# A change to a kernel

A Trainium2 kernel in raw Bass. Each change is traced through the code before it is run; then its result is given, and at the end why.

## The inputs

From the reference program:

~~~python
kernel_name = 'mk_gps_d1_gnn_r8_9a852e'
~~~

The reference program's inputs, by name, type and shape:

~~~text
x: float32 [6250, 512]
src: int32 [100000]
dst: int32 [100000]
L0_gnn_W_self: float32 [512, 512]
L0_gnn_W_neigh: float32 [512, 512]
L0_gnn_bias: float32 [512]
L0_gnn_gamma: float32 [512]
L0_gnn_beta: float32 [512]
L0_mix_norm_gamma: float32 [512]
L0_mix_w_qkv: float32 [1536, 512]
L0_mix_w_out: float32 [512, 512]
L0_mix_out_gamma: float32 [512]
L0_ffn_Wg: float32 [512, 8]
L0_ffn_bg: float32 [8]
L0_ffn_W1: float32 [8, 512, 256]
L0_ffn_b1: float32 [8, 256]
L0_ffn_W2: float32 [8, 256, 512]
L0_ffn_b2: float32 [8, 512]
~~~

## The kernel

This version passes the check below. Parts that the changes do not touch are left out, as marked.

~~~python
# ... lines 1 to 5 stand in the diff
F32, F16, I32 = mybir.dt.float32, mybir.dt.float16, mybir.dt.int32
ALU = mybir.AluOpType
ACT = mybir.ActivationFunctionType
AX = mybir.AxisListType
MAX_ALL = bass.bass_isa.ReduceOp.max
P = 128
N_NODES, DIM = 6250, 512
N_EDGES = 100000
HEADS, HEAD_DIM = 8, 64
PAIRS = HEADS // 2
EXPERTS, HIDDEN = 8, 256
EPS = 1e-5
TILES = -(-N_NODES // P)
# ... lines 19 to 21 left out
KC = DIM // P
GROUP = 2
GROUPS = -(-N_EDGES // (GROUP * P)) + 1
G_PART = 98
G_BLOCKS = GROUPS // G_PART
ENTRIES = 441
EDGE_COLS = GROUP * (GROUPS + 1)
PER_CHUNK = ENTRIES // CHUNKS
PER_STEP = 8
RING = 3
XS = 2048.0
BIG = 1e30
X1W = 528
# ... lines 35 to 42 stand in the diff
        ctx.callback(self.clear)
    def clear(self):
        if self.named:
            self.nc.clear_and_free_semaphores(self.named)
            self.nc.all_engine_barrier()
    def sb(self, name, shape, dtype=F32):
        return self.ctx.enter_context(self.nc.sbuf_tensor(f"{self.stage}_{name}", shape, dtype))
    def ps(self, name, shape, dtype=F32):
        return self.ctx.enter_context(self.nc.psum_tensor(f"{self.stage}_{name}", shape, dtype))
    def sem(self, name):
        self.named.append(self.nc.alloc_semaphore(name=f"{self.stage}_{name}"))
        return self.named[-1]
    def sems(self, name, n):
        return [self.sem(f"{name}{i}") for i in range(n)]
def flat(ap):
    return ap.rearrange("p a b -> p (a b)")
def bcast(ap, n):
    return ap.unsqueeze(2).to_broadcast([ap.shape[0], ap.shape[1], n])
def wait_past(eng, sem, count):
    if not (isinstance(count, int) and count <= 0):
        eng.wait_ge(sem, count)
# ... lines 64 to 67 left out
def in_turn(eng, total, unroll, lag, body):
    for t in range(unroll):
        body(t, t)
    with eng.Fori(1, total // unroll) as c:
        for i in range(unroll):
            body(unroll * c + i, i)
    for t in range(total, total + lag):
        body(t, t % unroll)
def stage(total, t, lag):
    at = t - lag
    return at if not isinstance(t, int) or 0 <= at < total else None
def count_before(t, i):
    return t if i == 0 else t - 1
class Chain:
    def __init__(self, eng, sem, n, t):
        self.eng, self.sem, self.n, self.t, self.k = eng, sem, n, t, 0
    def __call__(self, ins):
        self.k += 1
        assert self.k <= self.n
        ins.then_inc(self.sem, 1)
        self.eng.wait_ge(self.sem, self.n * self.t + self.k)
def power_of_two(dve, link, out, biggest, one_over, tmp_i):
    link(dve.tensor_scalar(out, biggest, 1e-30, None, ALU.max))
# ... lines 91 to 96 stand in the diff
        x = m.sb("x", [P, CHUNK, DIM])
        xn = m.sb("xn", [P, CHUNK, DIM])
        halves = m.sb("halves", [P, CHUNK, 2, DIM], F16)
        stats = m.sb("stats", [P, CHUNK, 6])
# ... lines 101 to 112 left out
        wall = m.sb("wall", [P, 1])
        wscale = m.sb("wscale", [P, 1])
        wbits = m.sb("wbits", [P, 1], I32)
        unscale = m.sb("unscale", [P, 1])
# ... lines 117 to 129 stand in the diff
        oob = m.sb("oob", [P, (EXPERTS * BUCKET + P) // P], I32)
        psum_c = m.ps("psum_c", [P, 512])
        psum_e = [m.ps(f"psum_e{i}", [1, 512]) for i in range(3)]
        x_in, stored = m.sems("x_in", CHUNK), m.sems("stored", CHUNK)
        w_in, e_in, oob_st = m.sem("w_in"), m.sem("e_in"), m.sem("oob_st")
        x_free, stat_ok, mv_ok, veps_ok, sd_ok, inv_ok, scale_ok = (m.sem(s) for s in (
            "x_free", "stat_ok", "mv_ok", "veps_ok", "sd_ok", "inv_ok", "scale_ok"))
        hi_ok, lo_ok = m.sem("hi_ok"), m.sem("lo_ok")
        made, link_ok, wmax_ok, wall_ok = m.sem("made"), m.sem("link_ok"), m.sem("wmax_ok"), m.sem("wall_ok")
        split_ok, spare = m.sem("split_ok"), m.sem("spare")
        cnt_ok, prefix_ok, holds_ok, ent_ok = m.sem("cnt_ok"), m.sem("prefix_ok"), m.sem("holds_ok"), m.sem("ent_ok")
        var2_ok, sd2_ok = m.sem("var2_ok"), m.sem("sd2_ok")
        block = ctx.enter_context(nc.Block())
        @block.sync
        def _(sp):
# ... lines 145 to 168 left out
        def _(pool):
# ... lines 170 to 185 left out
            pool.affine_select(out=K.pad_bias[:, :], in_=K.pad_bias[:, :], compare_op=ALU.is_gt, fill=-BIG,
                               base=N_NODES, pattern=[[-P, TILES]], channel_multiplier=-1).then_inc(made, 1)
# ... lines 188 to 201 left out
        def _(act):
            def tiles(c):
                act.wait_ge(veps_ok, c + 1)
                act.activation(sd[:, :], veps[:, :], ACT.Sqrt).then_inc(sd_ok, 1)
                act.wait_ge(scale_ok, c + 1)
                for i in range(CHUNK):
                    wait_past(act, stored[i], 16 * c)
                    act.activation(xn[:, i, :], x[:, i, :], ACT.Identity, bias=shift[:, i:i + 1],
                                   scale=scale[:, i:i + 1]).then_inc(x_free, 1)
                    act.wait_ge(x_free, CHUNK * c + i + 1)
                    act.copy(halves[:, i, 0, :], xn[:, i, :]).then_inc(hi_ok, 1)
            chunks(act, tiles)
            act.wait_ge(var2_ok, 1)
            act.activation(sd_all[:, :], inv_all[:, :], ACT.Sqrt).then_inc(sd2_ok, 1)
        @block.tensor
        def _(pe):
            pe.wait_ge(made, 11)
            pe.wait_ge(cnt_ok, 1)
            pe.matmul(psum_c[0:G_PART, 0:G_BLOCKS], K.upper[0:G_PART, 0:G_PART], gcount[:, :], start=True, stop=True)
# ... lines 221 to 230 stand in the diff
            done = [0]
            def link(ins):
                done[0] += 1
                ins.then_inc(link_ok, 1)
                dve.wait_ge(link_ok, done[0])
            def edge_tables():
                dve.wait_ge(e_in, 48)
                dve.wait_ge(made, 11)
                link(dve.tensor_copy(K.dst[:, :], dst_i[:, :]))
                link(dve.memset(K.ent[:, :, :], 0))
# ... lines 241 to 273 stand in the diff
                    link(dve.tensor_scalar(wq[:, k, :], wq[:, k, :], gam[:, k:k + 1], None, ALU.mult))
                dve.tensor_reduce(wmax[:, :], flat(wq[:, :, :]), AX.X, ALU.max,
                                  apply_absolute_value=True).then_inc(wmax_ok, 1)
            def weights_split():
# ... lines 278 to 280 left out
                dve.scalar_tensor_tensor(out=flat(K.wq_lo[:, :, :]), in0=flat(wq[:, :, :]), scalar=wscale[:, :],
                                         in1=flat(K.wq_hi[:, :, :]), op0=ALU.mult, op1=ALU.subtract).then_inc(split_ok, 1)
# ... lines 283 to 321 left out
def aggregate(nc, K, D):
    with ExitStack() as ctx:
        m = Memory(nc, ctx, "aggregate")
        rows = m.sb("rows", [P, RING, GROUP, 2 * DIM], F16)
        picks = m.sb("picks", [P, RING, GROUP, P], F16)
        cols = m.sb("cols", [P, RING, GROUP], I32)
# ... lines 328 to 335 left out
        rq, pad_bias = m.sb("rq", [P, CHUNK]), m.sb("pad_bias", [P, CHUNK])
# ... lines 337 to 341 left out
        ag = [m.ps(f"ag{i}", [P, DIM]) for i in range(2)]
        dg = m.ps("dg", [P, 512])
# ... lines 344 to 346 left out
        gathered, col_ok, picks_ok, ag_ok, acc_ok = (m.sem(s) for s in (
            "gathered_x", "col_ok", "picks_ok", "ag_ok", "acc_ok"))
        g_in = K.g_in
        spare = m.sem("spare")
        xr_in, tp_ok, xt_ok = m.sem("xr_in"), m.sem("tp_ok"), m.sem("xt_ok")
# ... lines 352 to 356 left out
        block = ctx.enter_context(nc.Block())
        @block.sync
        def _(sp):
            def chunk(c):
                for i in range(CHUNK):
                    t = CHUNK * c + i
                    wait_past(sp, tp_ok, t)
                    sp.dma_start(flat(xrow[:, :, :]), D["table"][bass.ds(t * P, P), :]).then_inc(xr_in, 16)
                    if i > 0:
                        sp.wait_ge(q_done, t)
                        sp.dma_start(D["q"][bass.ds((t - 1) * P, P), :], flat(q[:, :, :])).then_inc(q_st, 16)
                sp.wait_ge(q_done, CHUNK * c + CHUNK)
                sp.dma_start(D["q"][bass.ds((CHUNK * c + CHUNK - 1) * P, P), :], flat(q[:, :, :])).then_inc(q_st, 16)
            chunks(sp, chunk)
            sp.wait_ge(q_st, 16 * TILES)
        @block.gpsimd
        def _(pool):
            pool.memset(vbuf[:, :, :, P:P + 1], 1.0).then_inc(ones_ok, 1)
            def chunk(c):
                for e in range(PER_CHUNK):
                    n, slot = PER_CHUNK * c + e, e % RING
                    group = pool.value_load(K.ent[0:1, 0, bass.ds(n, 1)], min_val=0, max_val=EDGE_COLS - GROUP)
                    wait_past(pool, ag_ok, n - RING + 1)
                    pool.tensor_copy(cols[:, slot, :], K.src[:, bass.ds(group, GROUP)]).then_inc(col_ok, 1)
                    pool.wait_ge(col_ok, n + 1)
                    pool.sem_inc(spare, 1)
                    for u in range(GROUP):
                        pool.indirect_dma_start(rows[:, slot, u, :], None, D["table"],
                                                bass.IndirectOffsetOnAxis(ap=cols[:, slot, u:u + 1], axis=0)
                                                ).then_inc(g_in[slot], 16)
            chunks(pool, chunk)
        @block.tensor
        def _(pe):
            def entry(c, e):
                n, slot = PER_CHUNK * c + e, e % RING
                pe.wait_ge(g_in[slot], 16 * GROUP * (PER_CHUNK // RING * c + e // RING + 1))
                pe.wait_ge(picks_ok, n + 1)
                wait_past(pe, acc_ok, n if e == 0 else n - 1)
                for u in range(GROUP):
                    for h in range(2):
                        pe.matmul(ag[e % 2][:, :], picks[:, slot, u, :], rows[:, slot, u, h * DIM:(h + 1) * DIM],
                                  start=(u == 0 and h == 0), stop=(u == GROUP - 1 and h == 1))
                for u in range(GROUP):
                    mm = pe.matmul(dg[:, e % 2:e % 2 + 1], picks[:, slot, u, :], K.ones16[:, :],
                                   start=(u == 0), stop=(u == GROUP - 1))
                mm.then_inc(ag_ok, 1)
# ... lines 403 to 490 left out
        def _(dve):
# ... lines 492 to 500 left out
            def take(c, e):
# ... lines 502 to 507 left out
                deg = K.deg[:, bass.ds(win, 1)]
                dve.tensor_tensor(deg, deg, dg[:, e % 2:e % 2 + 1], ALU.add).then_inc(acc_ok, 1)
                pick(c, e + 1) if e < PER_CHUNK - 1 else pick(c + 1, 0)
            def chunk(c):
# ... lines 512 to 543 left out
                for p in range(PAIRS):
                    ins = dve.tensor_scalar(diag[:, p, :], K.ident[:, :], m_new[:, p:p + 1], None, ALU.mult)
                ins.then_inc(diag_ok, 1)
# ... lines 547 to 549 left out
                for i in range(CHUNK):
                    dve.tensor_tensor(kbuf[:, i, :], kbuf[:, i, :], bank_b[:, :], ALU.subtract).then_inc(k_less, 1)
# ... lines 552 to 555 left out
                for p in range(PAIRS):
                    ins = dve.scalar_tensor_tensor(out=K.context[:, p, :], in0=K.context[:, p, :],
                                                   scalar=decay[:, p:p + 1], in1=ct[p // 2][:, p % 2, :],
                                                   op0=ALU.mult, op1=ALU.add)
# ... lines 560 to 565 stand in the diff
        w32 = m.sb("w32", [P, 2, KC, DIM])
        wo = m.sb("wo", [P, KC, DIM])
        wmax, wall, wscale = m.sb("wmax", [P, 1]), m.sb("wall", [P, 1]), m.sb("wscale", [P, 1])
        wbits = m.sb("wbits", [P, 1], I32)
# ... lines 570 to 574 left out
        w_in, o_in, v_in = m.sem("w_in"), m.sem("o_in"), m.sem("v_in")
        link_ok, wmax_ok, wall_ok = m.sem("link_ok"), m.sem("wmax_ok"), m.sem("wall_ok")
        heads_ok, tp_ok, heads_t_ok, c2_ok, c2_in = (m.sem(s) for s in ("heads_ok", "tp_ok", "heads_t_ok", "c2_ok", "c2_in"))
        block = ctx.enter_context(nc.Block())
        @block.sync
        def _(sp):
            sp.dma_start(w32[:, 0, :, :], D["w_self"]).then_inc(w_in, 16)
            sp.dma_start(w32[:, 1, :, :], D["w_neigh"]).then_inc(w_in, 16)
            sp.dma_start(wo[:, :, :], D["w_out"]).then_inc(o_in, 16)
            for i, name in enumerate(("bias", "gamma", "beta", "out_gamma")):
                sp.dma_start(K.vec[:, i, :], D[name].to_broadcast([P, DIM])).then_inc(v_in, 16)
            sp.dma_start(K.wg[:, :, :], D["w_gate"]).then_inc(v_in, 16)
            sp.dma_start(K.bg[:, :], D["b_gate"].to_broadcast([P, EXPERTS])).then_inc(v_in, 16)
            sp.wait_ge(v_in, 96)
        @block.gpsimd
        def _(pool):
            pool.wait_ge(wmax_ok, 1)
            pool.partition_all_reduce(wall[:, :], wmax[:, :], P, MAX_ALL).then_inc(wall_ok, 1)
        @block.tensor
        def _(pe):
            pe.wait_ge(heads_ok, 1)
            for p in range(PAIRS):
                mm = pe.transpose(tp[:, p, :], heads[:, p, :], K.ident[:, :])
            mm.then_inc(tp_ok, 1)
            pe.wait_ge(heads_t_ok, 1)
            pe.wait_ge(o_in, 16)
            for p in range(PAIRS):
                mm = pe.matmul(c2[p][:, :], heads_t[:, p, :], wo[:, p, :], start=True, stop=True)
            mm.then_inc(c2_ok, 1)
        @block.scalar
        def _(act):
            act.wait_ge(tp_ok, 1)
            act.copy(heads_t[:, :, :], tp[:, :, :]).then_inc(heads_t_ok, 1)
            act.wait_ge(c2_ok, 1)
            for p in range(PAIRS):
                act.copy(K.c2[:, p, :], c2[p][:, :]).then_inc(c2_in, 1)
        @block.vector
        def _(dve):
            done = [0]
            def link(ins):
                done[0] += 1
                ins.then_inc(link_ok, 1)
                dve.wait_ge(link_ok, done[0])
# ... lines 618 to 639 left out
def mix(nc, K, D):
    with ExitStack() as ctx:
# ... lines 642 to 654 left out
        place, slot_f = m.sb("place", [P, EXPERTS]), m.sb("slot_f", [P, 1])
        slots, ids = m.sb("slots", [P, 1], I32), m.sb("ids", [P, 1], I32)
        tpx, tpm = m.ps("tpx", [P, 2 * KC, P], F16), m.ps("tpm", [P, 2 * KC, P], F16)
        tpq, tpy = m.ps("tpq", [P, KC, P]), m.ps("tpy", [P, KC, P])
# ... lines 659 to 668 stand in the diff
        def _(sp):
            def load(t):
                wait_past(sp, S.tpx_ok, t)
                sp.dma_start(flat(xrow[:, :, :]), D["table"][bass.ds(t * P, P), :]).then_inc(S.xr_in, 16)
                wait_past(sp, S.tpq_ok, t)
                sp.dma_start(flat(qrow[:, :, :]), D["q"][bass.ds(t * P, P), :]).then_inc(S.q_in, 16)
            def body(t, i):
                if (a := stage(TILES, t, 0)) is not None:
                    load(a)
                if (a := stage(TILES, t, LAG_GO)) is not None:
                    wait_past(sp, S.sum_ok, a)
                    sp.dma_start(xres[:, :], D["x"][bass.ds(a * P, P), :]).then_inc(S.xres_in, 16)
                if (a := stage(TILES, t, LAG_TAIL)) is not None:
                    sp.wait_ge(S.hot_ok, a + 1)
# ... lines 683 to 686 left out
        def _(pool):
            def body(t, i):
# ... lines 689 to 704 left out
        def _(pe):
            def body(t, i):
                tile, go, tail = (stage(TILES, t, n) for n in (0, LAG_GO, LAG_TAIL))
                if tail is not None:
                    pe.wait_ge(S.y_ok, tail + 1)
                    wait_past(pe, S.y_t_ok, tail)
                    for k in range(KC):
                        mm = pe.transpose(tpy[:, k, :], y[:, (i - LAG_TAIL) % CHUNK, k, :], K.ident[:, :])
                    mm.then_inc(S.tpy_ok, 1)
                if tile is not None:
                    pe.wait_ge(S.xr_in, 16 * (tile + 1))
                    wait_past(pe, S.x_t_ok, tile)
                    for k in range(2 * KC):
                        mm = pe.transpose(tpx[:, k, :], xrow[:, k, :], K.ident16[:, :])
# ... lines 719 to 790 left out
        def _(dve):
# ... lines 792 to 794 left out
            def body(t, i):
# ... lines 796 to 819 left out
                if go is not None:
# ... lines 821 to 849 left out
                    dve.scalar_tensor_tensor(out=x1[:, n, DIM + 1:DIM + 2], in0=mv1[:, 0:1], scalar=-1.0,
                                             in1=x1[:, n, DIM:DIM + 1], op0=ALU.mult, op1=ALU.mult).then_inc(S.norm1_ok, 1)
                if tail is not None:
                    link = Chain(dve, S.chain_d, 4, tail)
                    dve.wait_ge(S.rank_ok, tail + 1)
                    wait_past(dve, S.ids_st, 16 * tail)
# ... lines 856 to 859 left out
                    dve.tensor_scalar(ids[:, :], K.node[:, :], 0.0, None, ALU.add)
                    link(dve.tensor_scalar(K.node[:, :], K.node[:, :], float(P), None, ALU.add))
                    dve.tensor_tensor(K.run[:, :], K.run[:, :], total, ALU.add).then_inc(S.slot_ok, 1)
                    dve.wait_ge(S.slot_ok, tail + 1)
# ... lines 864 to 870 stand in the diff
        b1, b2 = m.sb("b1", [P, 2, EXPERTS]), m.sb("b2", [P, EXPERTS, DIM])
        e_row, e_int = m.sb("e_row", [1, 6, EXPERTS]), m.sb("e_int", [1, EXPERTS], I32)
        t_in, t_val = m.sb("t_in", [1, XT, EXPERTS]), m.sb("t_val", [1, 2, XT, EXPERTS])
# ... lines 874 to 876 left out
        rows, out = m.sb("rows", [P, U, X1W]), m.sb("out", [P, U, DIM])
        y, y_t = m.sb("y", [P, 2, KC, P]), m.sb("y_t", [P, 2, KC, P])
        h, h_t, f = m.sb("h", [P, 2, HIDDEN]), m.sb("h_t", [P, 2, 2, P]), m.sb("f", [P, DIM])
        ex, score = m.sb("ex", [P, EXPERTS]), m.sb("score", [P, U])
        tpy = [m.ps(f"tpy{i}", [P, KC, P]) for i in range(2)]
# ... lines 882 to 890 stand in the diff
            return t // U + 1 if isinstance(t, int) else (t - i) // U + 1
        @block.sync
        def _(sp):
            sp.dma_start(w1[:, :, :, :], D["w1"]).then_inc(S.w_in, 16)
            sp.dma_start(w2[:, :, :, :], D["w2"]).then_inc(S.w_in, 16)
            sp.dma_start(b1[:, :, :], D["b1"]).then_inc(S.b_in, 16)
            sp.dma_start(flat(b2[:, :, :]), D["b2"].to_broadcast([P, EXPERTS * DIM])).then_inc(S.b_in, 16)
            sp.wait_ge(S.lots_ok, 1)
            def round_(c):
                for i in range(U):
                    t = U * c + i
                    at = sp.value_load(lots[0:1, 1, bass.ds(t, 1)], min_val=0, max_val=EXPERTS * BUCKET)
                    wait_past(sp, out_st[i], 16 * c)
                    sp.sem_inc(S.gone, 1)
# ... lines 905 to 909 left out
        def _(pool):
# ... lines 911 to 923 left out
            def scatter(t, j):
                pool.wait_ge(S.out_ok, t + 1)
                pool.sem_inc(S.spare, 1)
                pool.indirect_dma_start(D["out"], bass.IndirectOffsetOnAxis(ap=idx[:, j:j + 1], axis=0), out[:, j, :],
                                        None, bounds_check=ROWS - 1, oob_is_err=False).then_inc(out_st[j], 16)
# ... lines 929 to 931 left out
            for t in range(XT - 5, XT):
                scatter(t, t % U)
            for i in range(U):
                pool.wait_ge(out_st[i], 16 * (XT // U))
# ... lines 936 to 950 stand in the diff
                    for k in range(KC):
# ... lines 952 to 966 stand in the diff
                    for k in range(2):
                        mm = pe.matmul(fp[b][:, :], h_t[:, b, k, :], flat(w2[:, bass.ds(e, 1), k, :]), start=(k == 0),
                                       stop=(k == 1))
# ... lines 970 to 990 stand in the diff
                                   bias=rows[:, i, DIM + 1:DIM + 2], scale=rows[:, i, DIM:DIM + 1]).then_inc(S.y_ok, 1)
# ... lines 992 to 998 stand in the diff
            def link(ins):
                done[0] += 1
                ins.then_inc(S.link_ok, 1)
                dve.wait_ge(S.link_ok, done[0])
# ... lines 1003 to 1026 left out
            link(dve.tensor_tensor(t_sum[:, 0, :], t_sum[:, 0, :], K.pos[0:1, 0:XT], ALU.mult))
            link(dve.tensor_scalar(t_sum[:, 0, :], t_sum[:, 0, :], float(P), float(EXPERTS * BUCKET), ALU.mult, ALU.add))
            link(dve.tensor_tensor(lots[:, 1, :], t_sum[:, 0, :], t_sum[:, 1, :], ALU.add))
            dve.tensor_copy(lots[:, 0, :], t_sum[:, 2, :]).then_inc(S.lots_ok, 1)
# ... lines 1031 to 1041 stand in the diff
                    for k in range(2):
# ... lines 1043 to 1050 stand in the diff
                    dve.tensor_tensor(f[:, :], fp[b][:, :], flat(b2[:, bass.ds(e, 1), :]), ALU.add).then_inc(S.f_ok, 1)
                    dve.wait_ge(S.f_ok, a + 1)
                    if not (isinstance(a, int) and a < U):
# ... lines 1054 to 1082 stand in the diff
            K.c2, K.vec = m2.sb("c2", [P, PAIRS, DIM]), m2.sb("vec", [P, 4, DIM])
            K.wg, K.bg, K.falling = m2.sb("wg", [P, KC, EXPERTS]), m2.sb("bg", [P, EXPERTS]), m2.sb("falling", [P, EXPERTS])
            K.unscale = m2.sb("unscale", [P, 1])
            fold(nc, K, D)
# ... lines 1087 to 1089 left out
def lay_out(a):
    def rows(w):
# ... lines 1092 to 1095 left out
    src = np.zeros(edges, np.int32)
    src[:N_EDGES] = a["src"]
    dst = np.full(edges, -1, np.int32)
# ... lines 1099 to 1126 left out
    D = {k: nc.dram_tensor(f"in_{k}", v.shape, mybir.dt.from_np(v.dtype), kind="ExternalInput").ap()
         for k, v in arrays.items()}
    for k, s, d in (("table", (ROWS, 2 * DIM), F16), ("q", (ROWS, DIM), F32), ("perm", (EXPERTS * BUCKET + P, 1), I32),
                    ("x1", (ROWS, X1W), F32)):
        D[k] = nc.dram_tensor(f"dram_{k}", s, d, kind="Internal").ap()
# ... lines 1132 to 1135 left out
~~~

## The check

Each version is built for the chip and then run in the instruction-level simulator with its race detector on. The run must end, and the outputs must be finite and agree with the reference within bounds. A version can fail by a data race, a semaphore race, a deadlock, NaN or inf, wrong values, a read of memory that it has not written, or a refusal by the build. The simulator fills memory that was never written with NaN and refuses most reads of bytes that still belong to an earlier tile.

## Change 1, to the kernel above

~~~diff
--- before.py
+++ after.py
@@ -1,5 +1,4 @@
 from contextlib import ExitStack
-from types import SimpleNamespace
 import numpy as np
 import concourse.bass as bass
 import concourse.mybir as mybir
@@ -35,8 +34,11 @@
 BUCKET = ROWS
 XT = ROWS // P + EXPERTS - 1
 UNROLL = 8
+ROUNDS = 44
 assert CHUNKS * CHUNK == TILES and G_PART * G_BLOCKS == GROUPS and PER_CHUNK * CHUNKS == ENTRIES
 assert GROUPS + TILES - 1 <= ENTRIES
+class Names:
+    pass
 class Memory:
     def __init__(self, nc, ctx, stage):
         self.nc, self.ctx, self.stage, self.named = nc, ctx, stage, []
@@ -91,6 +93,24 @@
     link(dve.tensor_scalar(tmp_i, out.bitcast(I32), 0x7F800000, None, ALU.bitwise_and))
     link(dve.tensor_scalar(one_over, tmp_i.bitcast(F32), 2.0 ** -14, None, ALU.mult))
     link(dve.reciprocal(out, one_over))
+def entry_groups(dve, link, K, begun, holds):
+    for b in range(G_BLOCKS):
+        link(dve.tensor_scalar(begun[:, :], K.pos[0:G_PART, 0:ENTRIES], K.gstart[:, b:b + 1], None, ALU.is_ge))
+        ins = dve.scalar_tensor_tensor(out=holds[:, b, :], in0=K.pos[0:G_PART, 0:ENTRIES], scalar=K.gend[:, b:b + 1],
+                                       in1=begun[:, :], op0=ALU.is_lt, op1=ALU.mult)
+        if b < G_BLOCKS - 1:
+            link(ins)
+    return ins
+def entry_sums(pe, K, psum_e, holds):
+    for r in range(3):
+        for b in range(G_BLOCKS):
+            mm = pe.matmul(psum_e[r][:, 0:ENTRIES], K.lhs[:, r, b:b + 1], holds[:, b, :],
+                           start=(b == 0), stop=(b == G_BLOCKS - 1))
+    return mm
+def entry_values(dve, link, K, psum_e, wrow):
+    link(dve.tensor_scalar(K.ent[:, 0, 0:ENTRIES], psum_e[0][:, 0:ENTRIES], float(GROUPS), float(GROUP), ALU.add, ALU.mult))
+    link(dve.tensor_tensor(wrow[:, :], psum_e[2][:, 0:ENTRIES], K.pos[0:1, 0:ENTRIES], ALU.mult))
+    link(dve.tensor_tensor(K.ent[:, 1, 0:ENTRIES], psum_e[1][:, 0:ENTRIES], wrow[:, :], ALU.add))
 def normalize(nc, K, D):
     with ExitStack() as ctx:
         m = Memory(nc, ctx, "normalize")
@@ -117,13 +137,9 @@
         dst_i = m.sb("dst_i", [P, EDGE_COLS], I32)
         dst_g = m.sb("dst_g", [G_PART, G_BLOCKS, GROUP * P], I32)
         gwin = m.sb("gwin", [G_PART, 2, G_BLOCKS], I32)
-        gfirst = m.sb("gfirst", [G_PART, G_BLOCKS])
         gcount = m.sb("gcount", [G_PART, G_BLOCKS])
         glast = m.sb("glast", [G_PART, G_BLOCKS])
-        gstart = m.sb("gstart", [G_PART, G_BLOCKS])
-        gend = m.sb("gend", [G_PART, G_BLOCKS])
         before = m.sb("before", [G_PART, G_BLOCKS])
-        lhs = m.sb("lhs", [G_PART, 3, G_BLOCKS])
         begun = m.sb("begun", [G_PART, ENTRIES])
         holds = m.sb("holds", [G_PART, G_BLOCKS, ENTRIES])
         wrow = m.sb("wrow", [1, ENTRIES])
@@ -221,10 +237,7 @@
             pe.matmul(psum_c[0:G_PART, G_BLOCKS:2 * G_BLOCKS], K.ones[0:G_PART, 0:G_PART], gcount[:, :],
                       start=True, stop=True).then_inc(prefix_ok, 1)
             pe.wait_ge(holds_ok, 1)
-            for r in range(3):
-                for b in range(G_BLOCKS):
-                    mm = pe.matmul(psum_e[r][:, 0:ENTRIES], lhs[:, r, b:b + 1], holds[:, b, :],
-                                   start=(b == 0), stop=(b == G_BLOCKS - 1))
+            mm = entry_sums(pe, K, psum_e, holds)
             mm.then_inc(ent_ok, 1)
         @block.vector
         def _(dve):
@@ -241,33 +254,30 @@
                 link(dve.tensor_reduce(gwin[:, 0, :], dst_g[:, :, :], AX.X, ALU.min))
                 link(dve.tensor_reduce(gwin[:, 1, :], dst_g[:, :, :], AX.X, ALU.max))
                 link(dve.tensor_scalar(gwin[:, :, :], gwin[:, :, :], 7, None, ALU.arith_shift_right))
-                link(dve.tensor_copy(gfirst[:, :], gwin[:, 0, :]))
+                link(dve.tensor_copy(K.gfirst[:, :], gwin[:, 0, :]))
                 link(dve.tensor_copy(glast[:, :], gwin[:, 1, :]))
-                link(dve.tensor_tensor(gcount[:, :], glast[:, :], gfirst[:, :], ALU.subtract))
+                link(dve.tensor_tensor(gcount[:, :], glast[:, :], K.gfirst[:, :], ALU.subtract))
                 dve.tensor_scalar(gcount[:, :], gcount[:, :], 1.0, None, ALU.add).then_inc(cnt_ok, 1)
                 dve.wait_ge(prefix_ok, 1)
                 link(dve.memset(before[:, 0:1], 0.0))
                 for b in range(1, G_BLOCKS):
                     link(dve.tensor_tensor(before[:, b:b + 1], before[:, b - 1:b],
                                            psum_c[0:G_PART, G_BLOCKS + b - 1:G_BLOCKS + b], ALU.add))
-                link(dve.tensor_tensor(gstart[:, :], before[:, :], psum_c[0:G_PART, 0:G_BLOCKS], ALU.add))
-                link(dve.tensor_tensor(gend[:, :], gstart[:, :], gcount[:, :], ALU.add))
-                link(dve.tensor_copy(lhs[:, 0, :], K.part[0:G_PART, :]))
-                link(dve.tensor_tensor(lhs[:, 1, :], gfirst[:, :], gstart[:, :], ALU.subtract))
-                link(dve.memset(lhs[:, 2, :], 1.0))
-                for b in range(G_BLOCKS):
-                    link(dve.tensor_scalar(begun[:, :], K.pos[0:G_PART, 0:ENTRIES], gstart[:, b:b + 1], None, ALU.is_ge))
-                    ins = dve.scalar_tensor_tensor(out=holds[:, b, :], in0=K.pos[0:G_PART, 0:ENTRIES],
-                                                   scalar=gend[:, b:b + 1], in1=begun[:, :],
-                                                   op0=ALU.is_lt, op1=ALU.mult)
-                    if b < G_BLOCKS - 1:
-                        link(ins)
+                link(dve.tensor_tensor(K.gstart[:, :], before[:, :], psum_c[0:G_PART, 0:G_BLOCKS], ALU.add))
+                link(dve.tensor_tensor(K.gend[:, :], K.gstart[:, :], gcount[:, :], ALU.add))
+                link(dve.tensor_copy(K.lhs[:, 0, :], K.part[0:G_PART, :]))
+                link(dve.tensor_tensor(K.lhs[:, 1, :], K.gfirst[:, :], K.gstart[:, :], ALU.subtract))
+                link(dve.memset(K.lhs[:, 2, :], 1.0))
+                ins = entry_groups(dve, link, K, begun, holds)
                 ins.then_inc(holds_ok, 1)
                 dve.wait_ge(ent_ok, 1)
-                link(dve.tensor_scalar(K.ent[:, 0, 0:ENTRIES], psum_e[0][:, 0:ENTRIES], float(GROUPS), float(GROUP),
-                                       ALU.add, ALU.mult))
-                link(dve.tensor_tensor(wrow[:, :], psum_e[2][:, 0:ENTRIES], K.pos[0:1, 0:ENTRIES], ALU.mult))
-                link(dve.tensor_tensor(K.ent[:, 1, 0:ENTRIES], psum_e[1][:, 0:ENTRIES], wrow[:, :], ALU.add))
+                entry_values(dve, link, K, psum_e, wrow)
+                link(dve.tensor_tensor(before[:, 0:1], before[:, G_BLOCKS - 1:G_BLOCKS],
+                                       psum_c[0:G_PART, 2 * G_BLOCKS - 1:2 * G_BLOCKS], ALU.add))
+                link(dve.tensor_scalar(wrow[:, 0:ROUNDS], K.pos[0:1, 1:ROUNDS + 1], float(ENTRIES), before[0:1, 0:1],
+                                       ALU.mult, ALU.is_lt))
+                link(dve.tensor_reduce(glast[0:1, 0:1], wrow[:, 0:ROUNDS], AX.X, ALU.add))
+                link(dve.tensor_copy(K.rounds[:, :], glast[0:1, 0:1]))
             def weights_max():
                 dve.wait_ge(w_in, 32)
                 for k in range(KC):
@@ -560,6 +570,87 @@
                 ins.then_inc(ct_done, 1)
             pick(0, 0)
             chunks(dve, chunk)
+def next_round(nc, K, D):
+    with ExitStack() as ctx:
+        m = Memory(nc, ctx, "list")
+        begun, holds = m.sb("begun", [G_PART, ENTRIES]), m.sb("holds", [G_PART, G_BLOCKS, ENTRIES])
+        wrow = m.sb("wrow", [1, ENTRIES])
+        psum_e = [m.ps(f"psum_e{i}", [1, 512]) for i in range(3)]
+        link_ok, holds_ok, ent_ok = m.sem("link_ok"), m.sem("holds_ok"), m.sem("ent_ok")
+        block = ctx.enter_context(nc.Block())
+        @block.tensor
+        def _(pe):
+            pe.wait_ge(holds_ok, 1)
+            entry_sums(pe, K, psum_e, holds).then_inc(ent_ok, 1)
+        @block.vector
+        def _(dve):
+            done = [0]
+            def link(ins):
+                done[0] += 1
+                ins.then_inc(link_ok, 1)
+                dve.wait_ge(link_ok, done[0])
+            link(dve.tensor_scalar(K.gstart[:, :], K.gstart[:, :], -float(ENTRIES), None, ALU.add))
+            link(dve.tensor_scalar(K.gend[:, :], K.gend[:, :], -float(ENTRIES), None, ALU.add))
+            link(dve.tensor_tensor(K.lhs[:, 1, :], K.gfirst[:, :], K.gstart[:, :], ALU.subtract))
+            entry_groups(dve, link, K, begun, holds).then_inc(holds_ok, 1)
+            dve.wait_ge(ent_ok, 1)
+            entry_values(dve, link, K, psum_e, wrow)
+    with ExitStack() as ctx:
+        m = Memory(nc, ctx, "further")
+        rows, picks = m.sb("rows", [P, GROUP, 2 * DIM], F16), m.sb("picks", [P, GROUP, P], F16)
+        cols = m.sb("cols", [P, GROUP], I32)
+        ag, dg = m.ps("ag", [P, DIM]), m.ps("dg", [P, 512])
+        g_in, col_ok, picks_ok, ag_ok, acc_ok, spare = (m.sem(s) for s in (
+            "g_in", "col_ok", "picks_ok", "ag_ok", "acc_ok", "spare"))
+        block = ctx.enter_context(nc.Block())
+        @block.gpsimd
+        def _(pool):
+            def entry(n):
+                group = pool.value_load(K.ent[0:1, 0, bass.ds(n, 1)], min_val=0, max_val=EDGE_COLS - GROUP)
+                wait_past(pool, ag_ok, n)
+                pool.tensor_copy(cols[:, :], K.src[:, bass.ds(group, GROUP)]).then_inc(col_ok, 1)
+                pool.wait_ge(col_ok, n + 1)
+                pool.sem_inc(spare, 1)
+                for u in range(GROUP):
+                    pool.indirect_dma_start(rows[:, u, :], None, D["table"],
+                                            bass.IndirectOffsetOnAxis(ap=cols[:, u:u + 1], axis=0)).then_inc(g_in, 16)
+            entry(0)
+            with pool.Fori(1, ENTRIES) as n:
+                entry(n)
+        @block.tensor
+        def _(pe):
+            def entry(n):
+                pe.wait_ge(g_in, 16 * GROUP * (n + 1))
+                pe.wait_ge(picks_ok, n + 1)
+                wait_past(pe, acc_ok, n)
+                for u in range(GROUP):
+                    for h in range(2):
+                        pe.matmul(ag[:, :], picks[:, u, :], rows[:, u, h * DIM:(h + 1) * DIM],
+                                  start=(u == 0 and h == 0), stop=(u == GROUP - 1 and h == 1))
+                for u in range(GROUP):
+                    mm = pe.matmul(dg[:, 0:1], picks[:, u, :], K.ones16[:, :], start=(u == 0), stop=(u == GROUP - 1))
+                mm.then_inc(ag_ok, 1)
+            entry(0)
+            with pe.Fori(1, ENTRIES) as n:
+                entry(n)
+        @block.vector
+        def _(dve):
+            def entry(n):
+                col = dve.value_load(K.ent[0:1, 0, bass.ds(n, 1)], min_val=0, max_val=EDGE_COLS - GROUP)
+                win = dve.value_load(K.ent[0:1, 1, bass.ds(n, 1)], min_val=0, max_val=TILES - 1)
+                wait_past(dve, acc_ok, n)
+                for u in range(GROUP):
+                    ins = dve.tensor_scalar(picks[:, u, :], K.iota16[:, :], K.dst[:, bass.ds(col + u, 1)],
+                                            K.base[:, bass.ds(win, 1)], ALU.subtract, ALU.is_equal)
+                ins.then_inc(picks_ok, 1)
+                dve.wait_ge(ag_ok, n + 1)
+                acc = flat(K.acc[:, bass.ds(win, 1), :])
+                dve.tensor_tensor(acc, acc, ag[:, :], ALU.add)
+                deg = K.deg[:, bass.ds(win, 1)]
+                dve.tensor_tensor(deg, deg, dg[:, 0:1], ALU.add).then_inc(acc_ok, 1)
+            entry(0)
+            with dve.Fori(1, ENTRIES) as n:
+                entry(n)
 def fold(nc, K, D):
     with ExitStack() as ctx:
         m = Memory(nc, ctx, "fold")
@@ -659,10 +750,16 @@
         g, o = m.ps("g", [P, DIM]), m.ps("o", [P, DIM])
         small = m.ps("small", [P, 512])
         lg, rank, total = small[:, 0:8], small[:, 8:16], small[:, 16:24]
-        names = ("xr_in q_in xres_in tpx_ok tpq_ok tpm_ok x_t_ok q_t_ok m_t_ok mean_ok hi_ok lo_ok g_ok o_ok h_ok "
-                 "var_ok sd_ok norm_ok hn_ok hg_ok on_ok sum_ok x1_ok var1_ok sd1_ok norm1_ok y_ok tpy_ok y_t_ok lg_ok "
-                 "hot_ok rank_ok slot_ok chain_a chain_b chain_c chain_d x1_st spare ids_ok").split()
-        S = SimpleNamespace(ids_st=K.ids_st, **{s: m.sem(s) for s in names})
+        S = Names()
+        S.ids_st = K.ids_st
+        (S.xr_in, S.q_in, S.xres_in, S.tpx_ok, S.tpq_ok, S.tpm_ok, S.x_t_ok, S.q_t_ok, S.m_t_ok, S.mean_ok,
+         S.hi_ok, S.lo_ok, S.g_ok, S.o_ok, S.h_ok, S.var_ok, S.sd_ok, S.norm_ok, S.hn_ok, S.on_ok, S.sum_ok,
+         S.x1_ok, S.var1_ok, S.sd1_ok, S.norm1_ok, S.y_ok, S.tpy_ok, S.y_t_ok, S.lg_ok, S.hot_ok, S.rank_ok,
+         S.slot_ok, S.chain_a, S.chain_b, S.chain_c, S.chain_d, S.x1_st, S.spare, S.ids_ok) = (
+            m.sem(name) for name in (
+             "xr_in q_in xres_in tpx_ok tpq_ok tpm_ok x_t_ok q_t_ok m_t_ok mean_ok hi_ok lo_ok g_ok o_ok h_ok "
+             "var_ok sd_ok norm_ok hn_ok on_ok sum_ok x1_ok var1_ok sd1_ok norm1_ok y_ok tpy_ok y_t_ok lg_ok "
+             "hot_ok rank_ok slot_ok chain_a chain_b chain_c chain_d x1_st spare ids_ok").split())
         LAG_GO, LAG_TAIL = 1, 3
         block = ctx.enter_context(nc.Block())
         @block.sync
@@ -864,7 +961,7 @@
             in_turn(dve, TILES, CHUNK, LAG_TAIL, body)
 def experts(nc, K, D):
     U = UNROLL
-    LAGS = SimpleNamespace(y=0, ty=1, h=2, th=3, f=4)
+    LAG_Y, LAG_TY, LAG_H, LAG_TH, LAG_F = range(5)
     with ExitStack() as ctx:
         m = Memory(nc, ctx, "experts")
         w1, w2 = m.sb("w1", [P, EXPERTS, KC, HIDDEN]), m.sb("w2", [P, EXPERTS, 2, DIM])
@@ -882,9 +979,12 @@
         hp = [m.ps(f"hp{i}", [P, HIDDEN]) for i in range(2)]
         tph = [m.ps(f"tph{i}", [P, 2, P]) for i in range(2)]
         fp = [m.ps(f"fp{i}", [P, DIM]) for i in range(2)]
-        names = ("w_in b_in link_ok lots_ok cleared y_ok sum_ok score_ok tpy_ok y_t_ok hp_ok h_ok tph_ok h_t_ok fp_ok "
-                 "f_ok out_ok spare gone").split()
-        S = SimpleNamespace(**{s: m.sem(s) for s in names})
+        S = Names()
+        (S.w_in, S.b_in, S.link_ok, S.lots_ok, S.cleared, S.y_ok, S.sum_ok, S.score_ok, S.tpy_ok, S.y_t_ok,
+         S.hp_ok, S.h_ok, S.tph_ok, S.h_t_ok, S.fp_ok, S.f_ok, S.out_ok, S.spare, S.gone) = (
+            m.sem(name) for name in (
+             "w_in b_in link_ok lots_ok cleared y_ok sum_ok score_ok tpy_ok y_t_ok hp_ok h_ok tph_ok h_t_ok "
+             "fp_ok f_ok out_ok spare gone").split())
         idx_in, rows_in, out_st = m.sems("idx_in", U), K.rows_in, K.out_st
         block = ctx.enter_context(nc.Block())
         def turns(t, i):
@@ -936,15 +1036,15 @@
         @block.tensor
         def _(pe):
             def body(t, i):
-                if (a := stage(XT, t, LAGS.ty)) is not None:
-                    b = (i - LAGS.ty) % 2
+                if (a := stage(XT, t, LAG_TY)) is not None:
+                    b = (i - LAG_TY) % 2
                     pe.wait_ge(S.y_ok, a + 1)
                     wait_past(pe, S.y_t_ok, a - 1)
                     for k in range(KC):
                         mm = pe.transpose(tpy[b][:, k, :], y[:, b, k, :], K.ident[:, :])
                     mm.then_inc(S.tpy_ok, 1)
-                if (a := stage(XT, t, LAGS.h)) is not None:
-                    b = (i - LAGS.h) % 2
+                if (a := stage(XT, t, LAG_H)) is not None:
+                    b = (i - LAG_H) % 2
                     e = pe.value_load(lots[0:1, 0, bass.ds(a, 1)], min_val=0, max_val=EXPERTS - 1)
                     pe.wait_ge(S.y_t_ok, a + 1)
                     wait_past(pe, S.h_ok, a - 1)
@@ -952,15 +1052,15 @@
                         mm = pe.matmul(hp[b][:, :], y_t[:, b, k, :], flat(w1[:, bass.ds(e, 1), k, :]), start=(k == 0),
                                        stop=(k == KC - 1))
                     mm.then_inc(S.hp_ok, 1)
-                if (a := stage(XT, t, LAGS.th)) is not None:
-                    b = (i - LAGS.th) % 2
+                if (a := stage(XT, t, LAG_TH)) is not None:
+                    b = (i - LAG_TH) % 2
                     pe.wait_ge(S.h_ok, a + 1)
                     wait_past(pe, S.h_t_ok, a - 1)
                     for k in range(2):
                         mm = pe.transpose(tph[b][:, k, :], h[:, b, k * P:(k + 1) * P], K.ident[:, :])
                     mm.then_inc(S.tph_ok, 1)
-                if (a := stage(XT, t, LAGS.f)) is not None:
-                    b = (i - LAGS.f) % 2
+                if (a := stage(XT, t, LAG_F)) is not None:
+                    b = (i - LAG_F) % 2
                     e = pe.value_load(lots[0:1, 0, bass.ds(a, 1)], min_val=0, max_val=EXPERTS - 1)
                     pe.wait_ge(S.h_t_ok, a + 1)
                     wait_past(pe, S.f_ok, a - 1)
@@ -970,21 +1070,21 @@
                     mm.then_inc(S.fp_ok, 1)
             pe.wait_ge(S.w_in, 32)
             pe.wait_ge(S.lots_ok, 1)
-            in_turn(pe, XT, U, LAGS.f, body)
+            in_turn(pe, XT, U, LAG_F, body)
         @block.scalar
         def _(act):
             def body(t, i):
-                if (a := stage(XT, t, LAGS.ty)) is not None:
-                    b = (i - LAGS.ty) % 2
+                if (a := stage(XT, t, LAG_TY)) is not None:
+                    b = (i - LAG_TY) % 2
                     act.wait_ge(S.tpy_ok, a + 1)
                     wait_past(act, S.hp_ok, a - 1)
                     act.copy(y_t[:, b, :, :], tpy[b][:, :, :]).then_inc(S.y_t_ok, 1)
-                if (a := stage(XT, t, LAGS.h)) is not None:
-                    b = (i - LAGS.h) % 2
+                if (a := stage(XT, t, LAG_H)) is not None:
+                    b = (i - LAG_H) % 2
                     act.wait_ge(S.hp_ok, a + 1)
                     wait_past(act, S.tph_ok, a - 1)
                     act.copy(h[:, b, :], hp[b][:, :]).then_inc(S.h_ok, 1)
-                if (a := stage(XT, t, LAGS.y)) is not None:
+                if (a := stage(XT, t, LAG_Y)) is not None:
                     act.wait_ge(rows_in[i], 16 * turns(a, i))
                     wait_past(act, S.tpy_ok, a - 1)
                     act.activation(y[:, i % 2, :, :].rearrange("p a b -> p (a b)"), rows[:, i, 0:DIM], ACT.Identity,
@@ -992,7 +1092,7 @@
                     wait_past(act, S.score_ok, a)
                     act.activation(ex[:, :], rows[:, i, DIM + 2:DIM + 2 + EXPERTS], ACT.Exp,
                                    accum_out=score[:, i:i + 1]).then_inc(S.sum_ok, 1)
-            in_turn(act, XT, U, LAGS.f, body)
+            in_turn(act, XT, U, LAG_F, body)
         @block.vector
         def _(dve):
             done = [0]
@@ -1031,11 +1131,11 @@
             dve.wait_ge(S.lots_ok, 1)
             dve.wait_ge(S.b_in, 32)
             def body(t, i):
-                if (a := stage(XT, t, LAGS.y)) is not None:
+                if (a := stage(XT, t, LAG_Y)) is not None:
                     dve.wait_ge(S.sum_ok, a + 1)
                     dve.reciprocal(score[:, i:i + 1], score[:, i:i + 1]).then_inc(S.score_ok, 1)
-                if (a := stage(XT, t, LAGS.th)) is not None:
-                    b = (i - LAGS.th) % 2
+                if (a := stage(XT, t, LAG_TH)) is not None:
+                    b = (i - LAG_TH) % 2
                     e = dve.value_load(lots[0:1, 0, bass.ds(a, 1)], min_val=0, max_val=EXPERTS - 1)
                     dve.wait_ge(S.tph_ok, a + 1)
                     wait_past(dve, S.fp_ok, a - 1)
@@ -1043,8 +1143,8 @@
                         ins = dve.tensor_scalar(h_t[:, b, k, :], tph[b][:, k, :], b1[:, k, bass.ds(e, 1)], 0.0,
                                                 ALU.add, ALU.max)
                     ins.then_inc(S.h_t_ok, 1)
-                if (a := stage(XT, t, LAGS.f)) is not None:
-                    b, j = (i - LAGS.f) % 2, (i - LAGS.f) % U
+                if (a := stage(XT, t, LAG_F)) is not None:
+                    b, j = (i - LAG_F) % 2, (i - LAG_F) % U
                     e = dve.value_load(lots[0:1, 0, bass.ds(a, 1)], min_val=0, max_val=EXPERTS - 1)
                     dve.wait_ge(S.fp_ok, a + 1)
                     wait_past(dve, S.out_ok, a)
@@ -1054,29 +1154,50 @@
                         dve.wait_ge(out_st[j], 16 * (turns(a, j) - 1))
                     dve.scalar_tensor_tensor(out=out[:, j, :], in0=f[:, :], scalar=score[:, j:j + 1],
                                              in1=rows[:, j, 0:DIM], op0=ALU.mult, op1=ALU.add).then_inc(S.out_ok, 1)
-            in_turn(dve, XT, U, LAGS.f, body)
+            in_turn(dve, XT, U, LAG_F, body)
 def program(nc, D):
     with ExitStack() as ctx:
         m = Memory(nc, ctx, "all")
-        K = SimpleNamespace(
-            g_in=m.sems("g_in", RING), ids_st=m.sem("ids_st"), rows_in=m.sems("rows_in", UNROLL),
-            out_st=m.sems("out_st", UNROLL),
-            ident=m.sb("ident", [P, P]), upper=m.sb("upper", [P, P]), ones=m.sb("ones", [P, P]),
-            ident16=m.sb("ident16", [P, P], F16), iota16=m.sb("iota16", [P, P], F16), ones16=m.sb("ones16", [P, 1], F16),
-            pos=m.sb("pos", [P, 512]), part=m.sb("part", [P, G_BLOCKS]), base=m.sb("base", [P, TILES]),
-            pad_bias=m.sb("pad_bias", [P, TILES]), rq=m.sb("rq", [P, TILES]), deg=m.sb("deg", [P, TILES]),
-            context=m.sb("context", [P, PAIRS, P + 1]), m_old=m.sb("m_old", [P, PAIRS]), run=m.sb("run", [P, EXPERTS]),
-            node=m.sb("node", [P, 1]), scratch=m.sb("scratch", [P, 64]))
+        K = Names()
+        K.g_in = m.sems("g_in", RING)
+        K.ids_st = m.sem("ids_st")
+        K.rows_in = m.sems("rows_in", UNROLL)
+        K.out_st = m.sems("out_st", UNROLL)
+        K.ident = m.sb("ident", [P, P])
+        K.upper = m.sb("upper", [P, P])
+        K.ones = m.sb("ones", [P, P])
+        K.ident16 = m.sb("ident16", [P, P], F16)
+        K.iota16 = m.sb("iota16", [P, P], F16)
+        K.ones16 = m.sb("ones16", [P, 1], F16)
+        K.pos = m.sb("pos", [P, 512])
+        K.part = m.sb("part", [P, G_BLOCKS])
+        K.base = m.sb("base", [P, TILES])
+        K.pad_bias = m.sb("pad_bias", [P, TILES])
+        K.rq = m.sb("rq", [P, TILES])
+        K.deg = m.sb("deg", [P, TILES])
+        K.context = m.sb("context", [P, PAIRS, P + 1])
+        K.m_old = m.sb("m_old", [P, PAIRS])
+        K.run = m.sb("run", [P, EXPERTS])
+        K.node = m.sb("node", [P, 1])
+        K.scratch = m.sb("scratch", [P, 64])
         acc_held = ctx.enter_context(ExitStack())
         K.acc = Memory(nc, acc_held, "held").sb("acc", [P, TILES, DIM])
         with ExitStack() as early:
             m2 = Memory(nc, early, "early")
             K.src, K.dst = m2.sb("src_cols", [P, EDGE_COLS], I32), m2.sb("dst_cols", [P, EDGE_COLS])
             K.ent = m2.sb("ent", [1, 2, ENTRIES + 7], I32)
+            K.rounds = m2.sb("rounds", [1, 1], I32)
+            K.gfirst, K.gstart, K.gend = (m2.sb(n, [G_PART, G_BLOCKS]) for n in ("gfirst", "gstart", "gend"))
+            K.lhs = m2.sb("lhs", [G_PART, 3, G_BLOCKS])
             K.kmax = m2.sb("kmax", [P, DIM])
             K.wq_hi, K.wq_lo = m2.sb("wq_hi", [P, KC, 3 * DIM], F16), m2.sb("wq_lo", [P, KC, 3 * DIM], F16)
             normalize(nc, K, D)
             aggregate(nc, K, D)
+            further = nc.values_load(K.rounds[0:1, 0:1], min_val=0, max_val=ROUNDS)
+            with nc.If(further > 0):
+                with nc.Fori(0, further):
+                    next_round(nc, K, D)
+            nc.all_engine_barrier()
         with ExitStack() as late:
             m2 = Memory(nc, late, "late")
             K.wn_hi, K.wn_lo = m2.sb("wn_hi", [P, 2, KC, DIM], F16), m2.sb("wn_lo", [P, 2, KC, DIM], F16)
~~~

### Trace

1. Hunks in order.
- `SimpleNamespace` gives way to `class Names`; `ROUNDS = 44` is added.
- Helpers `entry_groups`, `entry_sums`, `entry_values` take over code from `normalize`, using `K.gstart`, `K.gend`, `K.lhs`, `psum_e`, `K.ent`.
- `normalize`: `gfirst`, `gstart`, `gend`, `lhs` move to `K`; four linked VectorE instructions touch `before`, `psum_c`, `wrow`, `glast` and write `K.rounds`.
- `next_round`: stage "list" (three PSUM tensors, three semaphores) and stage "further" (`rows`, `picks`, `cols`, `ag`, `dg`, six semaphores).
- `mix`: the semaphore list is spelled out, `hg_ok` is gone.
- `experts`: `LAGS.*` become constants, the semaphore list is spelled out.
- `program`: `K` is built field by field; `K.rounds` and the four moved tensors go in `early`; `values_load`, `If`, `Fori`, barrier follow `aggregate`.

2. Constants. TILES = 49. GROUPS = ceil(100000/256) + 1 = 392 and G_BLOCKS = 392/98 = 4. EDGE_COLS = 786. The assert holds: 392 + 48 = 440 ≤ 441. PER_CHUNK × CHUNKS = 441.

3. Renamed lists. Does the tuple unpack? In `mix` the left side has 10 + 11 + 10 + 8 = 39 targets. The string has 15 + 13 + 11 = 39 names, in the same order. In `experts` the left has 10 + 9 = 19 and the string 14 + 5 = 19. `range(5)` gives y=0, ty=1, h=2, th=3, f=4, equal to the old `LAGS`. No printed line uses `S.hg_ok` or a leftover `LAGS`; the bodies left out cannot be checked. All 21 fields of the old `K` reappear with the same shapes.

4. Helpers in `normalize`. The moved instructions keep operands and order. `K.gfirst` is written by the `tensor_copy` before `gcount` reads it. `K.gstart`, `K.gend` and `K.lhs[:, 0..2]` are each written under `link`, so all are complete before the last `holds` write increments `holds_ok`. TensorE reads `K.lhs` only after `pe.wait_ge(holds_ok, 1)`. `entry_sums` returns the last matmul, which carries `ent_ok`; the Trainium skill, TensorE: Matmul & The Clock Gate, states that matmuls finish in program order.

5. First new instruction: `before[:, 0:1] = before[:, 3:4] + psum_c[0:98, 7:8]`. Is column 7 written? The second prefix matmul writes columns 4..7 and increments `prefix_ok`, which VectorE awaited. Does its `start=True` destroy columns 0..3? It clears bits only, and nothing accumulates there. Can TensorE be in that bank at this point? Its last work goes to `psum_e` and is complete at `ent_ok`. One input is in PSUM, the SBUF input starts at partition 0. The earlier read of `before` (for `gstart`) was linked, so the overwrite is ordered. The value is the total entry count on every partition.

6. Second and third. `wrow[:, 0:44] = (pos[1..44] × 441) < total`, with an immediate and one fp32 pointer scalar on partition 0. The last reader of `wrow` is the linked `tensor_tensor` closing `entry_values`. The reduce writes `glast[0:1, 0:1]`, whose last read (`gcount` subtract) was linked. The copy converts fp32 to the I32 `K.rounds`, again under `link`. The count equals ceil(total/441) − 1, at most 44, inside `max_val=ROUNDS`. Worst case 392 × 49 = 19208 ≤ 45 × 441 = 19845.

7. Value of `rounds` for these inputs. The kernel before the change handled 441 entries only and agreed with the reference. A dropped entry with real edges would lose them, and the assert gives total ≤ 441 for ordered `dst`. Then 441 × 1 < total is false, and `rounds` = 0. `nc.If(further > 0)` is not taken, and `next_round` is built but not executed.

8. Ordering of `values_load`. Is the sequencers' read of `K.rounds` ordered after the VectorE write? The write completes at its `link` wait inside `normalize`. `Memory.clear` then runs `clear_and_free_semaphores` and `all_engine_barrier()` at the end of `normalize`, and again after `aggregate`. Both of these barriers lie between write and read. `K.rounds` lives in `early`, still open at the load.

9. Space of `next_round`. PSUM: "list" takes 3 banks, "further" takes 2, after `aggregate` has released its own. SBUF: `begun` 1764 B + `holds` 7056 B + `wrow` 1764 B, then `rows` 4096 B + `picks` 512 B + `cols` 8 B, smaller than what `normalize` and `aggregate` held at the same level. `early` grows by 4 + 48 + 48 = 100 B before padding; 96 B of that leaves `normalize`, but `aggregate` carries all of it. The total there cannot be formed from the printed lines.

10. Operand legality in "further". GpSimd touches only SBUF and DRAM. The `picks` instruction has two register-offset pointer scalars, `K.dst` and `K.base`, both fp32; the Trainium skill, DVE: scalar operands, raw-bit mode, write accounting and state across instructions, requires a shared dtype, and that is met. `col + u` ≤ 785 < 786. Each `tensor_tensor` has one PSUM input. Matmul outputs are at most 512 fp32 columns.

11. Counts in "further", should it run. n=0: GpSimd copies, `col_ok`=1, two gathers bring `g_in` to 32; VectorE gives `picks_ok`=1; TensorE runs, `ag_ok`=1; VectorE adds, `acc_ok`=1. n=1: GpSimd waits `ag_ok` ≥ 1 before rewriting `cols` and `rows`, and that implies `g_in` ≥ 32. TensorE waits `g_in` ≥ 64 and `acc_ok` ≥ 1 before rewriting `ag`, `dg`. n=200: `g_in` ≥ 6432; n=440: `g_in` ≥ 14112. Gathers of entry n+1 cannot add to the count early, being held by `ag_ok`. The `acc` add has no increment of its own and relies on the following `deg` add; that path is not executed with `rounds` = 0.

12. Build of the control flow. `nc.Block()`, semaphore allocation, clearing and barriers are traced inside `nc.If` and `nc.Fori`. `next_round` is traced once, so each name occurs once. The Trainium skill does not say whether the builder accepts a block inside these constructs, and no printed line shows a refusal. GpSimd issues indirect DMAs onto a stage-local `g_in`, whereas the other printed indirect DMAs use `K` semaphores; at run time this `g_in` is never touched. On the untaken branch no semaphore changes, so the ones cleared after `aggregate` remain 0 for `fold`, and the closing `all_engine_barrier()` joins all engines.

13. Weighing. The executed path gains four linked VectorE instructions, one `values_load`, an untaken branch and a barrier. The riskiest new access is the read of `K.rounds` by `values_load`, closed by `link(dve.tensor_copy(K.rounds[:, :], ...))` and `self.nc.all_engine_barrier()` in `Memory.clear`. The remaining risk is a build refusal of the nested blocks, the stage-local gather semaphore or the 100 B of growth, none shown by printed lines. The forecast is that the version passes.

Verdict before the run: it passes the check (chance of passing: 66 in 100).

### Result

The version passed the check.

## Why change 1 passed

A near version failed with a data race:

~~~text
RaceCondition: Single-core race (core 0)
WRITE(late_wn_lo) without proper synchronization with prior op READ(early_rounds) which is Activation_sequencer instruction #592, but this WRITE is only synchronized with Activation_sequencer instructions through #590.
Prior Instruction I-15011 : ACT TensorLoad out=[R[Activation_tmp_load_early_rounds_15009]] in=[dt.int32@early_rounds_set:[[1, 1], [1, 1]]] 
[cut]
~~~

From that version to this one (the hunks that bear on the fault; 13 others are left out):

~~~diff
--- before.py
+++ after.py
@@ -1177,4 +1198,5 @@
                 with nc.Fori(0, further):
                     next_round(nc, K, D)
+            nc.all_engine_barrier()
         with ExitStack() as late:
             m2 = Memory(nc, late, "late")
~~~

The weak place is the end of `early`. `nc.values_load(K.rounds[0:1, 0:1], ...)` reads `early_rounds` after the last barrier of `aggregate`. `early` then closes, and `late` reuses its bytes. The rule comes from the Trainium skill, Trainium Architecture — The Big Picture: engines run in parallel and are ordered only through semaphores. Reused bytes therefore need every earlier reader ordered before the first new write.

Closing `early` orders nothing. `Memory.clear` runs `all_engine_barrier()` only `if self.named`, and that `m2` allocates no semaphore. Before the change, `aggregate` was last in `early`, so its own barrier covered every reader. The new load comes after that barrier. The barriers of `next_round` sit inside `nc.If(further > 0)`, which is likely not taken for these inputs.

The line `nc.all_engine_barrier()` after the `If` closes the gap, and the near version lacks it. Its message names the pair: WRITE(`late_wn_lo`) against the ACT `TensorLoad` I-15011 of `early_rounds`, sequencer instruction #592, with the write synchronized only through #590. The writing instruction is cut from the message; it is likely in the part of `fold` left out.

The pass likely never executes `next_round`, so its waits count as not run. Nothing here was run on a chip.

The trace in hindsight. The forecast was right, but it closed only half of the real risk. Steps 8 and 13 picked the `values_load` read and ordered it after the write of `K.rounds`. No step asked who overwrites those bytes afterwards. Step 12 said only that the closing barrier "joins all engines", though that line decides the case.

Step 3 is false in "15 + 13 + 11": the `mix` string holds 15 + 14 + 10 = 39 names.

Step 7 inferred `rounds` = 0 from the earlier pass, and steps 6 and 3 rested on left-out lines. The result settles the build doubts of steps 9 and 12. The unsignalled `acc` add of step 11 stands in the passing version, likely not run.

To carry over. When a change adds a register load or any other read after the last barrier of a memory scope, check the read in both directions: who wrote the bytes, and what orders the read before the next scope overwrites them. Barriers inside a conditional block do not count on the untaken path.
